# A change to a kernel

A Trainium2 kernel in raw Bass. Each change is traced through the code before it is run; then its result is given, and at the end why.

## The inputs

From the reference program:

~~~python
kernel_name = 'mk_rec_standalone_d1_rec_r8_ef249e'
_drawn_inputs = setup_inputs
def setup_inputs(seed: int=0):
    np.random.seed(seed)
    _w = jnp.asarray
    def _rec_inputs():
        import jax
        import jax.numpy as jnp
        _rk = jax.random.key(seed)
        r_q = -9.80646e-05 + 1.00041 * jax.random.normal(jax.random.fold_in(_rk, 1), (2048, 128), jnp.float32)
        r_k = -9.97791e-05 + 0.999858 * jax.random.normal(jax.random.fold_in(_rk, 2), (2048, 200, 128), jnp.float32)
        r_mask = jax.random.randint(jax.random.fold_in(_rk, 3), (2048, 200), 0, 2, jnp.int32)
        return (r_q, r_k, r_mask)
    r_q, r_k, r_mask = _rec_inputs()
    def _L0_rec_setup():
        import jax, jax.numpy as jnp
        import numpy as np
        B, L, D, H = (512, 200, 128, 64)
        NEG = -1000000000.0
        key = jax.random.key(seed)
        ks = jax.random.split(key, 6)
        q = jax.random.normal(ks[0], (B, D), dtype=jnp.float32)
        k = jax.random.normal(ks[1], (B, L, D), dtype=jnp.float32)
        mask = jax.random.randint(ks[2], (B, L), 0, 2, dtype=jnp.int32)
        W1 = jax.random.normal(ks[3], (4 * D, H), dtype=jnp.float32) * (1.0 / np.sqrt(4 * D))
        b1 = jnp.zeros((H,), dtype=jnp.float32)
        alpha = jnp.full((1,), 0.25, dtype=jnp.float32)
        W2 = jax.random.normal(ks[4], (H, 1), dtype=jnp.float32) * (1.0 / np.sqrt(H))
        b2 = jnp.zeros((1,), dtype=jnp.float32)
        return {'q': q, 'k': k, 'mask': mask, 'W1': W1, 'b1': b1, 'alpha': alpha, 'W2': W2, 'b2': b2}
    _L0_rec_all = _L0_rec_setup()
    _L0_rec_in = {k: v for k, v in _L0_rec_all.items() if k in ('W1', 'b1', 'alpha', 'W2', 'b2')}
    del _L0_rec_all
    return {'r_q': r_q, 'r_k': r_k, 'r_mask': r_mask, 'L0_rec_W1': _L0_rec_in['W1'], 'L0_rec_b1': _L0_rec_in['b1'], 'L0_rec_alpha': _L0_rec_in['alpha'], 'L0_rec_W2': _L0_rec_in['W2'], 'L0_rec_b2': _L0_rec_in['b2']}
def setup_inputs(seed=0):
    import zlib
    import numpy as np
    out = dict(_drawn_inputs(seed))
    spreads = {'L0_rec_b1': (0.0, 0.275)}
    factors = {}
    for name, (base, spread) in spreads.items():
        noise = np.random.default_rng([zlib.crc32(name.encode()), seed]).standard_normal(out[name].shape)
        drawn = base * np.exp(spread * noise) if base else spread * noise
        out[name] = jnp.asarray(drawn.astype(out[name].dtype))
    for name, factor in factors.items():
        out[name] = (out[name] * factor).astype(out[name].dtype)
    return out
~~~

## The kernel

This version passes the check below.

~~~python
from contextlib import ExitStack
import concourse.bass as bass
from concourse import mybir
F32 = mybir.dt.float32
I32 = mybir.dt.int32
ALU = mybir.AluOpType
ACT = mybir.ActivationFunctionType
AX_X = mybir.AxisListType.X
P = 128
B, L, D, H = 2048, 200, 128, 64
SUB = 16
KP = P // SUB
J = L // KP
TILES = B // SUB
GT = 4
GROUPS = TILES // GT
SLOTS = 10
LAG = 6
AHEAD = SLOTS - LAG - 1
STEPS = TILES + LAG + 2
QUADS = 4
QP = P // QUADS
HALF_Q = QP // 2
BQ = SUB // QUADS
CD = D // QP
HALVES = 2
PAIRS = 4
TBUF = 3
CUTS = [0, 6, 12, 18, J]
HEAD_J = 12
HSETS = 3
NEG = -1000000000.0
def ge(eng, sem, value):
    if value > 0:
        eng.wait_ge(sem, value)
def attention_pooling(nc, r_q, r_k, r_mask, W1, b1, alpha, W2, b2, out):
    k_tiles = r_k.rearrange("(n b) (i j) d -> n (b i) (j d)", b=SUB, i=KP)
    mask_rows = r_mask.rearrange("(g s c w) l -> g c s w l", s=GT, c=QUADS, w=BQ)
    out_rows = out.rearrange("(g s c w) d -> g c s w d", s=GT, c=QUADS, w=BQ)
    q_rows = r_q.rearrange("(t y a w) d -> a y t (w d)", y=QP, a=QUADS, w=BQ)
    w1_rows = W1.rearrange("(f x) h -> x f h", x=QP)
    probs_dram = nc.dram_tensor("probs_scratch", [2, P, L], F32, kind="Internal").ap()
    probs_tiles = probs_dram.rearrange("x (c h s w) (i j) -> x h s c (w i) j", c=QUADS, h=2, s=GT, i=KP)[:, 0]
    with ExitStack() as ctx:
        def sb(name, shape, dt=F32):
            return ctx.enter_context(nc.sbuf_tensor(name, shape, dt))
        def ps(name, shape):
            return ctx.enter_context(nc.psum_tensor(name, shape, F32))
        def sem(name):
            return ctx.enter_context(nc.semaphore(name))
        keys = sb("keys", [P, SLOTS, J * D])
        keysT = sb("keysT", [P, TBUF, J * P])
        weff = sb("weff", [P, 2, BQ, CD, H])
        act = sb("act", [P, HALVES, QUADS, L])
        masks = sb("masks", [P, 2, L], I32)
        logits = sb("logits", [P, L])
        expd = sb("expd", [P, 2, L])
        probs_k = sb("probs_k", [P, 2, GT, J])
        pool_w = sb("pool_w", [P, 2, J, SUB])
        parts = sb("parts", [P, GT, D])
        pooled = sb("pooled", [P, 2, D])
        neg_max = sb("neg_max", [P, 1])
        exp_sum = sb("exp_sum", [P, 2])
        inv_sum = sb("inv_sum", [P, 2])
        own_b = sb("own_b", [P, SUB])
        quad_b = sb("quad_b", [P, SUB])
        place = sb("place", [P, GT, P])
        neg = sb("neg", [P, L])
        nshift = sb("nshift", [P, GROUPS])
        qX = sb("qX", [P, TILES, BQ, CD])
        wq = sb("wq", [P, CD, H])
        wk = sb("wk", [P, CD, H])
        al = sb("al", [P, 1])
        al1 = sb("al1", [P, 1])
        sgn2 = sb("sgn2", [P, 1])
        sgn = sb("sgn", [P, 1])
        wp = sb("wp", [P, CD, H])
        b1s = sb("b1s", [P, 1])
        b1c = sb("b1c", [P, 1])
        b2c = sb("b2c", [P, 1])
        w2c = sb("w2c", [P, 1])
        w2win = sb("w2win", [P, 2 * HALF_Q - 2])
        biast = sb("biast", [P, TILES, HALVES, QUADS])
        hP = ps("hP", [P, 6, 512])
        scoreP = ps("scoreP", [P, 512])
        poolP = ps("poolP", [P, 512])
        keys_in = [sem(f"keys_in{x}") for x in range(SLOTS)]
        mask_in = [sem(f"mask_in{x}") for x in range(2)]
        q_in = sem("q_in")
        w1_in = sem("w1_in")
        params_in = sem("params_in")
        consts_base = sem("consts_base")
        consts_done = sem("consts_done")
        zeroed = sem("zeroed")
        fold = sem("fold")
        qx_done = sem("qx_done")
        bias_mm = sem("bias_mm")
        bias_done = sem("bias_done")
        shift_mm = sem("shift_mm")
        keysT_done = sem("keysT_done")
        weffq_done = sem("weffq_done")
        weff_done = sem("weff_done")
        main_done = sem("main_done")
        t_done = sem("t_done")
        act_done = sem("act_done")
        score_done = sem("score_done")
        logits_ready = sem("logits_ready")
        scores_read = sem("scores_read")
        max_done = sem("max_done")
        exp_done = sem("exp_done")
        inv_done = sem("inv_done")
        probs_out = sem("probs_out")
        probs_in = [sem(f"probs_in{x}") for x in range(2 * GT)]
        poolw_done = sem("poolw_done")
        part_done = sem("part_done")
        parts_done = sem("parts_done")
        pooled_done = sem("pooled_done")
        pooled_moved = sem("pooled_moved")
        out_done = [sem(f"out_done{x}") for x in range(2)]
        w1 = act[:].rearrange("p k a l -> p (k a l)")[:, 0:4 * CD * H].rearrange("p (f c h) -> p f c h", f=4, c=CD)
        bias = keysT[:, 2, 0:TILES * HALVES * QUADS].rearrange("p (n k a) -> p n k a", k=HALVES, a=QUADS)
        q_sb = keys[:, SLOTS - 1, 0:B // P * D]
        block = ctx.enter_context(nc.Block())
        @block.sync
        def _(sp):
            def load_keys(n):
                sp.dma_start(keys[:, n % SLOTS, :], k_tiles[n]).then_inc(keys_in[n % SLOTS], 16)
            def load_mask(g):
                for c in range(QUADS):
                    sp.dma_start(masks[QP * c:QP * c + HALF_Q, g % 2, :],
                                 mask_rows[g, c]).then_inc(mask_in[g % 2], 16)
            sp.dma_start(al[:], alpha.rearrange("(a b) -> a b", b=1).broadcast_to([P, 1])).then_inc(params_in, 16)
            sp.dma_start(b2c[:], b2.rearrange("(a b) -> a b", b=1).broadcast_to([P, 1])).then_inc(params_in, 16)
            for r in range(2):
                sp.dma_start(b1c[H * r:H * r + H, :], b1.rearrange("(a b) -> a b", b=1)).then_inc(params_in, 16)
                sp.dma_start(w2c[H * r:H * r + H, :], W2).then_inc(params_in, 16)
            for a in range(QUADS):
                sp.dma_start(q_sb[QP * a:QP * a + QP, :].rearrange("y (t e) -> y t e", e=BQ * D),
                             q_rows[a]).then_inc(q_in, 16)
            for a in range(QUADS):
                sp.dma_start(w1[QP * a:QP * a + QP].rearrange("x f c h -> x (f c) h"),
                             w1_rows).then_inc(w1_in, 16)
            load_keys(0)
            for n in range(1, SLOTS):
                if n == 3:
                    sp.wait_ge(zeroed, 1)
                    load_mask(0)
                    load_mask(1)
                if n == SLOTS - 1:
                    sp.wait_ge(qx_done, 1)
                load_keys(n)
            for n in range(STEPS):
                if SLOTS <= n + AHEAD < TILES:
                    sp.wait_ge(part_done, n + AHEAD - SLOTS + 1)
                    load_keys(n + AHEAD)
                g = n // GT - 1
                if n % GT == 1 and 0 <= g < GROUPS - 2:
                    sp.wait_ge(scores_read, g + 1)
                    load_mask(g + 2)
                if n % GT == 0 and 0 <= g < GROUPS:
                    sp.wait_ge(exp_done, g + 1)
                    ge(sp, poolw_done, (g - 1) * GT)
                    sp.dma_start(probs_dram[g % 2], expd[:, g % 2, :]).then_inc(probs_out, 16)
                    sp.wait_ge(probs_out, (g + 1) * 16)
                    for t in range(GT):
                        sp.dma_start(probs_k[:, g % 2, t, :], probs_tiles[g % 2, t]
                                     ).then_inc(probs_in[GT * (g % 2) + t], 16)
                m = n - 1 - LAG
                if m % GT == GT - 1 and 0 <= m < TILES:
                    g = m // GT
                    sp.wait_ge(pooled_moved, g + 1)
                    for c in range(QUADS):
                        sp.dma_start(out_rows[g, c], pooled[QP * c:QP * c + HALF_Q, g % 2, :]
                                     ).then_inc(out_done[g % 2], 16)
            for x in range(2):
                sp.wait_ge(out_done[x], 16 * QUADS * (GROUPS // 2))
        @block.gpsimd
        def _(pool):
            g_ = nc.gpsimd
            def weights(n):
                ge(pool, weff_done, n)
                ge(pool, main_done, PAIRS * (n - 1))
                g_.tensor_tensor(weff[:, n % 2, :, :, :], qX[:, n, :, :].unsqueeze(3).broadcast_to([P, BQ, CD, H]),
                                 wp[:].unsqueeze(1).broadcast_to([P, BQ, CD, H]), ALU.mult
                                 ).then_inc(weffq_done, 1)
                pool.wait_ge(weffq_done, n + 1)
                g_.tensor_tensor(weff[:, n % 2, :, :, :], weff[:, n % 2, :, :, :],
                                 wk[:].unsqueeze(1).broadcast_to([P, BQ, CD, H]), ALU.add
                                 ).then_inc(weff_done, 1)
            g_.memset(own_b[:], 1.0).then_inc(consts_base, 1)
            g_.memset(quad_b[:], 0.0).then_inc(consts_base, 1)
            g_.memset(place[:], 0.0).then_inc(consts_base, 1)
            pool.wait_ge(fold, 7)
            pool.wait_ge(qx_done, 1)
            weights(0)
            pool.wait_ge(consts_base, 3)
            g_.affine_select(out=own_b[:], in_=own_b[:], compare_op=ALU.is_ge, fill=0.0, base=0,
                             pattern=[[-KP, SUB]], channel_multiplier=1).then_inc(consts_base, 1)
            pool.wait_ge(consts_base, 4)
            g_.affine_select(out=own_b[:], in_=own_b[:], compare_op=ALU.is_ge, fill=0.0, base=KP - 1,
                             pattern=[[KP, SUB]], channel_multiplier=-1).then_inc(consts_base, 1)
            for c in range(QUADS):
                pool.wait_ge(consts_base, 5 + c)
                g_.affine_select(out=quad_b[:], in_=quad_b[:], compare_op=ALU.not_equal, fill=1.0,
                                 base=-QP * c, pattern=[[-1, SUB]], channel_multiplier=1
                                 ).then_inc(consts_base, 1)
            pool.wait_ge(consts_base, 5 + QUADS)
            for t in range(GT):
                g_.tensor_copy(place[:, t, :].rearrange("p (c z) -> p c z", c=QUADS)[:, :, BQ * t:BQ * t + BQ],
                               quad_b[:].rearrange("p (c w) -> p c w", c=QUADS)).then_inc(consts_done, 1)
            for n in range(STEPS):
                if n + 1 < TILES:
                    weights(n + 1)
                m = n + 1 - LAG
                if 0 <= m < TILES:
                    g, t = m // GT, m % GT
                    pool.wait_ge(probs_in[GT * (g % 2) + t], (g // 2 + 1) * 16)
                    ge(pool, part_done, m - 1)
                    g_.tensor_tensor(pool_w[:, m % 2, :, :],
                                     probs_k[:, g % 2, t, :].unsqueeze(2).broadcast_to([P, J, SUB]),
                                     own_b[:].unsqueeze(1).broadcast_to([P, J, SUB]), ALU.mult
                                     ).then_inc(poolw_done, 1)
        @block.scalar
        def _(act_e):
            a_ = nc.scalar
            def scale_pair(p):
                if not 0 <= p < PAIRS * TILES:
                    return
                n, k, pair = p // PAIRS, p // 2 % 2, p % 2
                act_e.wait_ge(main_done, p + 1)
                if pair == 0:
                    ge(act_e, score_done, HALVES * (n - 1) + k + 1)
                for a in (2 * pair, 2 * pair + 1):
                    a_.activation(act[:, k, a, :], hP[:, 2 * (p % HSETS) + a % 2, 0:L], ACT.Identity,
                                  bias=biast[:, n, k, a:a + 1], scale=al[:]).then_inc(t_done, 1)
            def fill(g):
                a_.activation(logits[:], neg[:], ACT.Identity, bias=nshift[:, g:g + 1]).then_inc(logits_ready, 1)
            a_.preload_act_table(ACT.Exp)
            act_e.wait_ge(bias_done, QUADS + 1)
            for n in range(STEPS):
                m = n - 1 - LAG
                if 0 <= m < TILES:
                    act_e.wait_ge(part_done, m + 1)
                    ge(act_e, pooled_done, m // GT)
                    a_.activation(parts[:, m % GT, :], poolP[:, 0:D], ACT.Copy).then_inc(parts_done, 1)
                scale_pair(PAIRS * n - 1)
                scale_pair(PAIRS * n)
                if n == 0:
                    act_e.wait_ge(fold, 11)
                    fill(0)
                g = n // GT - 1
                if n % GT == 0 and 0 <= g < GROUPS:
                    act_e.wait_ge(max_done, g + 1)
                    ge(act_e, probs_out, (g - 1) * 16)
                    ge(act_e, inv_done, g - 1)
                    a_.activation(expd[:, g % 2, :], logits[:], ACT.Exp, bias=neg_max[:],
                                  accum_out=exp_sum[:, g % 2:g % 2 + 1]).then_inc(exp_done, 1)
                    if g + 1 < GROUPS:
                        act_e.wait_ge(exp_done, g + 1)
                        fill(g + 1)
                if m % GT == GT - 1 and 0 <= m < TILES:
                    g = m // GT
                    act_e.wait_ge(pooled_done, g + 1)
                    act_e.wait_ge(inv_done, g + 1)
                    ge(act_e, out_done[g % 2], g // 2 * 16 * QUADS)
                    a_.activation(pooled[:, g % 2, :], poolP[:, D:2 * D], ACT.Copy,
                                  scale=inv_sum[:, g % 2:g % 2 + 1]).then_inc(pooled_moved, 1)
                scale_pair(PAIRS * n + 1)
                scale_pair(PAIRS * n + 2)
        @block.vector
        def _(dve):
            v_ = nc.vector
            def transpose_piece(n, piece):
                if n >= TILES:
                    return
                if piece == 0:
                    dve.wait_ge(keys_in[n % SLOTS], (n // SLOTS + 1) * 16)
                    ge(dve, main_done, PAIRS * (n + 1 - TBUF))
                j0, j1 = CUTS[piece:piece + 2]
                v_.transpose(keysT[:, n % TBUF, j0 * D:j1 * D], keys[:, n % SLOTS, j0 * D:j1 * D]).then_inc(keysT_done, 1)
            def activate(p):
                if not 0 <= p < PAIRS * TILES:
                    return
                k, pair = p // 2 % 2, p % 2
                dve.wait_ge(t_done, 2 * p + 2)
                bank = 2 * (p % HSETS)
                v_.tensor_tensor(act[:, k, 2 * pair:2 * pair + 2, :], hP[:, bank:bank + 2, 0:L],
                                 act[:, k, 2 * pair:2 * pair + 2, :], ALU.max).then_inc(act_done, 1)
            def mask_scores(g):
                dve.wait_ge(score_done, HALVES * GT * (g + 1))
                dve.wait_ge(logits_ready, g + 1)
                dve.wait_ge(mask_in[g % 2], (g // 2 + 1) * (16 * QUADS))
                v_.copy_predicated(logits[:].rearrange("p (i j) -> p i j", i=KP),
                                   masks[:, g % 2, :].rearrange("p (i j) -> p i j", i=KP),
                                   scoreP[:, 0:L].rearrange("p (j i) -> p i j", i=KP)
                                   ).then_inc(scores_read, 1)
                dve.wait_ge(scores_read, g + 1)
                ge(dve, exp_done, g)
                v_.tensor_reduce(neg_max[:], logits[:], AX_X, ALU.max, negate=True).then_inc(max_done, 1)
            v_.memset(masks[:].rearrange("p a l -> p (a l)"), 0).then_inc(zeroed, 1)
            v_.memset(scoreP[:], 0.0)
            v_.memset(poolP[:], 0.0)
            v_.memset(w2win[:], 0.0).then_inc(zeroed, 1)
            v_.memset(neg[:], NEG).then_inc(zeroed, 1)
            dve.wait_ge(q_in, 16 * QUADS)
            v_.transpose(qX[:].rearrange("p (t y) w c -> p t (w c) y", y=QP), q_sb).then_inc(qx_done, 1)
            dve.wait_ge(w1_in, 16 * QUADS)
            dve.wait_ge(params_in, 6 * 16)
            v_.tensor_scalar(sgn2[:], al[:], 1.0, 2.0, ALU.is_le, ALU.mult).then_inc(fold, 1)
            v_.tensor_tensor(wq[:], w1[:, 0, :, :], w1[:, 2, :, :], ALU.add).then_inc(fold, 1)
            v_.tensor_tensor(wk[:], w1[:, 1, :, :], w1[:, 2, :, :], ALU.subtract).then_inc(fold, 1)
            dve.wait_ge(fold, 1)
            v_.tensor_scalar(sgn[:], sgn2[:], 1.0, None, ALU.subtract).then_inc(fold, 1)
            dve.wait_ge(fold, 4)
            v_.tensor_scalar(wk[:], wk[:], sgn[:], None, ALU.mult).then_inc(fold, 1)
            v_.tensor_scalar(wp[:], w1[:, 3, :, :], sgn[:], None, ALU.mult).then_inc(fold, 1)
            v_.tensor_scalar(wq[:], wq[:], sgn[:], None, ALU.mult).then_inc(fold, 1)
            v_.tensor_scalar(b1s[:], b1c[:], sgn[:], None, ALU.mult).then_inc(fold, 1)
            v_.tensor_scalar(al1[:], al[:], 1.0, None, ALU.subtract).then_inc(fold, 1)
            dve.wait_ge(zeroed, 2)
            for r in range(2):
                mm = v_.tensor_scalar(w2win[H * r:H * r + H, HALF_Q - 2 + r:HALF_Q - 1 + r], w2c[H * r:H * r + H, :],
                                      sgn[H * r:H * r + H, :], None, ALU.mult)
            mm.then_inc(fold, 1)
            for piece in range(2):
                transpose_piece(0, piece)
            dve.wait_ge(bias_mm, 1)
            dve.wait_ge(fold, 9)
            for a in range(QUADS):
                v_.tensor_scalar(bias[:, :, :, a], hP[:, a, 0:TILES * HALVES].rearrange("p (n k) -> p n k", k=HALVES),
                                 b1s[:], None, ALU.add).then_inc(bias_done, 1)
            dve.wait_ge(bias_done, QUADS)
            v_.tensor_scalar(biast[:], bias[:], al1[:], None, ALU.mult).then_inc(bias_done, 1)
            for piece in range(2, 4):
                transpose_piece(0, piece)
            dve.wait_ge(shift_mm, 1)
            v_.tensor_scalar(nshift[:], scoreP[:, 0:GROUPS], b2c[:], -1.0, ALU.add, ALU.mult).then_inc(fold, 1)
            for piece in range(2):
                transpose_piece(1, piece)
            for n in range(STEPS):
                g = n // GT - 1
                group = n % GT == 0 and 0 <= g < GROUPS
                transpose_piece(n + 1, 2)
                activate(PAIRS * n - 1)
                transpose_piece(n + 1, 3)
                activate(PAIRS * n)
                if group:
                    mask_scores(g)
                transpose_piece(n + 2, 0)
                activate(PAIRS * n + 1)
                if group:
                    dve.wait_ge(exp_done, g + 1)
                    ge(dve, pooled_moved, g - 1)
                    v_.reciprocal(inv_sum[:, g % 2:g % 2 + 1], exp_sum[:, g % 2:g % 2 + 1]).then_inc(inv_done, 1)
                transpose_piece(n + 2, 1)
                activate(PAIRS * n + 2)
        @block.tensor
        def _(pe):
            t_ = nc.tensor
            def pair_block(p, c):
                n, k, pair = p // PAIRS, p // 2 % 2, p % 2
                kT = keysT[:, n % TBUF, :].rearrange("p (j c y) -> p j c y", j=J, c=CD)
                for a in (2 * pair, 2 * pair + 1):
                    for r in range(2):
                        w = 2 * k + r
                        mm = t_.matmul(hP[H * r:H * r + H, 2 * (p % HSETS) + a % 2, 0:L],
                                       weff[QP * a:QP * a + QP, n % 2, w, c, :],
                                       kT[QP * a:QP * a + QP, :, c, KP * w:KP * w + KP],
                                       start=(c == 0), stop=(c == CD - 1))
                return mm
            def first_layer(p):
                begins = p < PAIRS * TILES
                if begins:
                    if p % PAIRS == 0:
                        pe.wait_ge(keysT_done, (len(CUTS) - 1) * (p // PAIRS + 1))
                        pe.wait_ge(weff_done, p // PAIRS + 1)
                    ge(pe, act_done, p - HSETS + 1)
                for c in range(CD // 2):
                    if p > 0:
                        mm = pair_block(p - 1, c + CD // 2)
                        if c == CD // 2 - 1:
                            mm.then_inc(main_done, 1)
                    if begins:
                        pair_block(p, c)
            def second_layer(n, k):
                pe.wait_ge(act_done, PAIRS * n + 2 * k + 2)
                if n == 0 and k == 0:
                    pe.wait_ge(fold, 11)
                if n % GT == 0 and k == 0:
                    ge(pe, scores_read, n // GT)
                t = HALVES * (n % GT) + k
                for a in range(QUADS):
                    mm = t_.matmul(scoreP[QP * a:QP * a + HALF_Q, 0:L],
                                   w2win[:, HALF_Q - 2 - 2 * t:2 * HALF_Q - 2 - 2 * t],
                                   act[:, k, a, :], start=(t == 0), stop=(t == HALVES * GT - 1))
                mm.then_inc(score_done, 1)
            def pool_keys(m, j0, j1):
                if j0 == 0:
                    pe.wait_ge(poolw_done, m + 1)
                    ge(pe, parts_done, m)
                    ge(pe, pooled_moved, m // GT)
                for j in range(j0, j1):
                    c = j % QUADS
                    mm = t_.matmul(poolP[QP * c:QP * c + SUB, 0:D], pool_w[:, m % 2, j, :],
                                   keys[:, m % SLOTS, j * D:(j + 1) * D], start=(j < QUADS), stop=(j + QUADS >= J))
                if j1 == J:
                    mm.then_inc(part_done, 1)
            def add_parts(g):
                pe.wait_ge(consts_done, GT)
                pe.wait_ge(parts_done, GT * (g + 1))
                for t in range(GT):
                    mm = t_.matmul(poolP[:, D:2 * D], place[:, t, :], parts[:, t, :], start=(t == 0),
                                   stop=(t == GT - 1))
                mm.then_inc(pooled_done, 1)
            pe.wait_ge(fold, 7)
            pe.wait_ge(qx_done, 1)
            q_cols = qX[:].rearrange("p n (k r) c -> p r c n k", r=2)
            for c in range(CD):
                for a in range(QUADS):
                    for r in range(2):
                        mm = t_.matmul(hP[H * r:H * r + H, a, 0:TILES * HALVES], wq[QP * a:QP * a + QP, c, :],
                                       q_cols[QP * a:QP * a + QP, r, c], start=(c == 0), stop=(c == CD - 1))
            mm.then_inc(bias_mm, 1)
            pe.wait_ge(fold, 10)
            pe.wait_ge(bias_done, QUADS)
            by_group = bias[:].rearrange("p (g s) k a -> p s k a g", s=GT)
            for s in range(GT):
                for k in range(HALVES):
                    t = HALVES * s + k
                    for a in range(QUADS):
                        mm = t_.matmul(scoreP[QP * a:QP * a + HALF_Q, 0:GROUPS],
                                       w2win[:, HALF_Q - 2 - 2 * t:2 * HALF_Q - 2 - 2 * t], by_group[:, s, k, a, :],
                                       start=(t == 0), stop=(t == HALVES * GT - 1))
            mm.then_inc(shift_mm, 1)
            for n in range(STEPS):
                m = n - LAG
                late = n > LAG and m % GT == 0
                if n < TILES:
                    first_layer(PAIRS * n)
                    first_layer(PAIRS * n + 1)
                if n == TILES:
                    first_layer(PAIRS * n)
                if late and m <= TILES:
                    add_parts(m // GT - 1)
                if 0 <= m < TILES and not late:
                    pool_keys(m, 0, HEAD_J)
                if 0 <= n - 1 < TILES:
                    second_layer(n - 1, 1)
                if n < TILES:
                    first_layer(PAIRS * n + 2)
                    first_layer(PAIRS * n + 3)
                if 0 <= m < TILES:
                    pool_keys(m, 0 if late else HEAD_J, J)
                if n < TILES:
                    second_layer(n, 0)
_INS = ["r_q", "r_k", "r_mask", "L0_rec_W1", "L0_rec_b1", "L0_rec_alpha", "L0_rec_W2", "L0_rec_b2"]
def kernel(**inputs):
    import numpy as np
    import concourse.bacc as bacc
    from concourse.bass_utils import run_bass_kernel_spmd
    nc = bacc.Bacc("TRN2", target_bir_lowering=False, num_devices=1)
    arrays, args = {}, []
    for name in _INS:
        a = np.ascontiguousarray(inputs[name])
        arrays[f"in_{name}"] = a
        args.append(nc.dram_tensor(f"in_{name}", a.shape, mybir.dt.from_np(a.dtype), kind="ExternalInput").ap())
    args.append(nc.dram_tensor("out_rows", (B, D), F32, kind="ExternalOutput").ap())
    attention_pooling(nc, *args)
    r = run_bass_kernel_spmd(nc, [arrays], core_ids=[0])
    return r.results[0]["out_rows"]
~~~

## The check

Each version is built for the chip and then run in the instruction-level simulator with its race detector on. The run must end, and the outputs must be finite and agree with the reference within bounds. A version can fail by a data race, a semaphore race, a deadlock, NaN or inf, wrong values, a read of memory that it has not written, or a refusal by the build. The simulator fills memory that was never written with NaN and refuses most reads of bytes that still belong to an earlier tile. The race detector takes semaphore waits and drains, with what follows from them, as order. Queue order serves between TensorE's matmuls and transposes, except in the row-tile case below; on another engine it does not order a compute instruction's write after an earlier compute instruction's read, whatever the distance. It also counts as data races, when nothing orders them, two engines on one PSUM bank and 32-partition quadrant, reads included; two matmuls from different row tiles of one tiling mode into one bank and quadrant; and two Pool instructions in which different Q7 cores both read or both write the same 16 partitions, the cores being counted from each operand's start partition. A wait on an engine's compute instruction covers its earlier compute instructions. Most reads of SBUF or PSUM bytes last written under another tensor's name are refused, padding included.

## Change 1, to the kernel above

~~~diff
--- before.py
+++ after.py
@@ -1,3 +1,4 @@
+import math
 from contextlib import ExitStack
 import concourse.bass as bass
 from concourse import mybir
@@ -27,8 +28,15 @@
 PAIRS = 4
 TBUF = 3
 CUTS = [0, 6, 12, 18, J]
+PIECES = len(CUTS) - 1
+LOAD_CUT = [0, 9, 18, J]
+LOADS = len(LOAD_CUT) - 1
+LANES = 4
 HEAD_J = 12
 HSETS = 3
+BLOCK = 256
+BLOCK_AT = 65
+STEP_LEN = 392
 NEG = -1000000000.0
 def ge(eng, sem, value):
     if value > 0:
@@ -84,7 +92,9 @@
         hP = ps("hP", [P, 6, 512])
         scoreP = ps("scoreP", [P, 512])
         poolP = ps("poolP", [P, 512])
-        keys_in = [sem(f"keys_in{x}") for x in range(SLOTS)]
+        keys_in = [[sem(f"keys_in{y}_{x}") for x in range(LOADS)] for y in range(LANES)]
+        block_begun = sem("block_begun")
+        head_done = sem("head_done")
         mask_in = [sem(f"mask_in{x}") for x in range(2)]
         q_in = sem("q_in")
         w1_in = sem("w1_in")
@@ -120,11 +130,140 @@
         w1 = act[:].rearrange("p k a l -> p (k a l)")[:, 0:4 * CD * H].rearrange("p (f c h) -> p f c h", f=4, c=CD)
         bias = keysT[:, 2, 0:TILES * HALVES * QUADS].rearrange("p (n k a) -> p n k a", k=HALVES, a=QUADS)
         q_sb = keys[:, SLOTS - 1, 0:B // P * D]
+        begun = []
         block = ctx.enter_context(nc.Block())
+        @block.tensor
+        def _(pe):
+            t_ = nc.tensor
+            waits, sent, blocks, step = 0, BLOCK_AT, 0, (0, 0)
+            def wait(sem, value):
+                nonlocal waits
+                if value > 0:
+                    pe.wait_ge(sem, value)
+                    waits += 1
+            def matmul(*args, **flags):
+                nonlocal waits, sent
+                sent += waits // 2 + 4
+                waits = 0
+                return t_.matmul(*args, **flags)
+            def in_new_block():
+                nonlocal blocks
+                new = sent // BLOCK > blocks
+                blocks = sent // BLOCK
+                if new and GT <= step[0] < TILES:
+                    begun.append(step[0] + (sent - step[1]) / STEP_LEN)
+                    return True
+                return False
+            def pair_block(p, c):
+                n, k, pair = p // PAIRS, p // 2 % 2, p % 2
+                kT = keysT[:, n % TBUF, :].rearrange("p (j c y) -> p j c y", j=J, c=CD)
+                for a in (2 * pair, 2 * pair + 1):
+                    for r in range(2):
+                        w = 2 * k + r
+                        mm = matmul(hP[H * r:H * r + H, 2 * (p % HSETS) + a % 2, 0:L],
+                                       weff[QP * a:QP * a + QP, n % 2, w, c, :],
+                                       kT[QP * a:QP * a + QP, :, c, KP * w:KP * w + KP],
+                                       start=(c == 0), stop=(c == CD - 1))
+                        if r == 0 and a % 2 == 0 and in_new_block():
+                            mm.then_inc(block_begun, 1)
+                return mm
+            def first_layer(p):
+                begins = p < PAIRS * TILES
+                if begins:
+                    if p % PAIRS == 0:
+                        wait(keysT_done, PIECES * (p // PAIRS + 1))
+                        wait(weff_done, p // PAIRS + 1)
+                    wait(act_done, p - HSETS + 1)
+                for c in range(CD // 2):
+                    if p > 0:
+                        mm = pair_block(p - 1, c + CD // 2)
+                        if c == CD // 2 - 1:
+                            mm.then_inc(main_done, 1)
+                    if begins:
+                        pair_block(p, c)
+            def second_layer(n, k):
+                wait(act_done, PAIRS * n + 2 * k + 2)
+                if n == 0 and k == 0:
+                    wait(fold, 11)
+                if n % GT == 0 and k == 0:
+                    wait(scores_read, n // GT)
+                t = HALVES * (n % GT) + k
+                for a in range(QUADS):
+                    mm = matmul(scoreP[QP * a:QP * a + HALF_Q, 0:L],
+                                   w2win[:, HALF_Q - 2 - 2 * t:2 * HALF_Q - 2 - 2 * t],
+                                   act[:, k, a, :], start=(t == 0), stop=(t == HALVES * GT - 1))
+                    if a == 0 and in_new_block():
+                        mm.then_inc(block_begun, 1)
+                mm.then_inc(score_done, 1)
+            def pool_keys(m, j0, j1):
+                if j0 == 0:
+                    wait(poolw_done, m + 1)
+                    wait(parts_done, m)
+                    wait(pooled_moved, m // GT)
+                for j in range(j0, j1):
+                    c = j % QUADS
+                    mm = matmul(poolP[QP * c:QP * c + SUB, 0:D], pool_w[:, m % 2, j, :],
+                                   keys[:, m % SLOTS, j * D:(j + 1) * D], start=(j < QUADS), stop=(j + QUADS >= J))
+                    if c == 1 and in_new_block():
+                        mm.then_inc(block_begun, 1)
+                mm.then_inc(part_done if j1 == J else head_done, 1)
+            def add_parts(g):
+                wait(consts_done, GT)
+                wait(parts_done, GT * (g + 1))
+                for t in range(GT):
+                    mm = matmul(poolP[:, D:2 * D], place[:, t, :], parts[:, t, :], start=(t == 0),
+                                   stop=(t == GT - 1))
+                mm.then_inc(pooled_done, 1)
+            wait(fold, 7)
+            wait(qx_done, 1)
+            q_cols = qX[:].rearrange("p n (k r) c -> p r c n k", r=2)
+            for c in range(CD):
+                for a in range(QUADS):
+                    for r in range(2):
+                        mm = matmul(hP[H * r:H * r + H, a, 0:TILES * HALVES], wq[QP * a:QP * a + QP, c, :],
+                                       q_cols[QP * a:QP * a + QP, r, c], start=(c == 0), stop=(c == CD - 1))
+            mm.then_inc(bias_mm, 1)
+            wait(fold, 10)
+            wait(bias_done, QUADS)
+            by_group = bias[:].rearrange("p (g s) k a -> p s k a g", s=GT)
+            for s in range(GT):
+                for k in range(HALVES):
+                    t = HALVES * s + k
+                    for a in range(QUADS):
+                        mm = matmul(scoreP[QP * a:QP * a + HALF_Q, 0:GROUPS],
+                                       w2win[:, HALF_Q - 2 - 2 * t:2 * HALF_Q - 2 - 2 * t], by_group[:, s, k, a, :],
+                                       start=(t == 0), stop=(t == HALVES * GT - 1))
+            mm.then_inc(shift_mm, 1)
+            for n in range(STEPS):
+                step = (n, sent)
+                m = n - LAG
+                late = n > LAG and m % GT == 0
+                if n < TILES:
+                    first_layer(PAIRS * n)
+                    first_layer(PAIRS * n + 1)
+                if n == TILES:
+                    first_layer(PAIRS * n)
+                if late and m <= TILES:
+                    add_parts(m // GT - 1)
+                if 0 <= m < TILES and not late:
+                    pool_keys(m, 0, HEAD_J)
+                if 0 <= n - 1 < TILES:
+                    second_layer(n - 1, 1)
+                if n < TILES:
+                    first_layer(PAIRS * n + 2)
+                    first_layer(PAIRS * n + 3)
+                if 0 <= m < TILES:
+                    pool_keys(m, 0 if late else HEAD_J, J)
+                if n < TILES:
+                    second_layer(n, 0)
         @block.sync
         def _(sp):
+            def load_part(n, x):
+                at = slice(LOAD_CUT[x] * D, LOAD_CUT[x + 1] * D)
+                sp.dma_start(keys[:, n % SLOTS, at], k_tiles[n][:, at]).then_inc(keys_in[n % LANES][x], 16)
             def load_keys(n):
-                sp.dma_start(keys[:, n % SLOTS, :], k_tiles[n]).then_inc(keys_in[n % SLOTS], 16)
+                for x in range(LOADS):
+                    load_part(n, x)
             def load_mask(g):
                 for c in range(QUADS):
                     sp.dma_start(masks[QP * c:QP * c + HALF_Q, g % 2, :],
@@ -142,6 +281,9 @@
                              w1_rows).then_inc(w1_in, 16)
             load_keys(0)
             for n in range(1, SLOTS):
+                if n > 2:
+                    for x in range(LOADS):
+                        sp.wait_ge(keys_in[(n - 2) % LANES][x], ((n - 2) // LANES + 1) * 16)
                 if n == 3:
                     sp.wait_ge(zeroed, 1)
                     load_mask(0)
@@ -149,29 +291,62 @@
                 if n == SLOTS - 1:
                     sp.wait_ge(qx_done, 1)
                 load_keys(n)
-            for n in range(STEPS):
-                if SLOTS <= n + AHEAD < TILES:
-                    sp.wait_ge(part_done, n + AHEAD - SLOTS + 1)
-                    load_keys(n + AHEAD)
-                g = n // GT - 1
-                if n % GT == 1 and 0 <= g < GROUPS - 2:
-                    sp.wait_ge(scores_read, g + 1)
-                    load_mask(g + 2)
-                if n % GT == 0 and 0 <= g < GROUPS:
-                    sp.wait_ge(exp_done, g + 1)
-                    ge(sp, poolw_done, (g - 1) * GT)
-                    sp.dma_start(probs_dram[g % 2], expd[:, g % 2, :]).then_inc(probs_out, 16)
-                    sp.wait_ge(probs_out, (g + 1) * 16)
-                    for t in range(GT):
-                        sp.dma_start(probs_k[:, g % 2, t, :], probs_tiles[g % 2, t]
-                                     ).then_inc(probs_in[GT * (g % 2) + t], 16)
-                m = n - 1 - LAG
-                if m % GT == GT - 1 and 0 <= m < TILES:
-                    g = m // GT
-                    sp.wait_ge(pooled_moved, g + 1)
-                    for c in range(QUADS):
-                        sp.dma_start(out_rows[g, c], pooled[QP * c:QP * c + HALF_Q, g % 2, :]
-                                     ).then_inc(out_done[g % 2], 16)
+            def first_at(place):
+                return sum(at < place for at in begun)
+            def write_probs(g):
+                sp.wait_ge(exp_done, g + 1)
+                ge(sp, poolw_done, (g - 1) * GT)
+                sp.dma_start(probs_dram[g % 2], expd[:, g % 2, :]).then_inc(probs_out, 16)
+            def read_probs(g):
+                sp.wait_ge(probs_out, (g + 1) * 16)
+                for t in range(GT):
+                    sp.dma_start(probs_k[:, g % 2, t, :], probs_tiles[g % 2, t]
+                                 ).then_inc(probs_in[GT * (g % 2) + t], 16)
+            def write_out(g):
+                sp.wait_ge(pooled_moved, g + 1)
+                for c in range(QUADS):
+                    sp.dma_start(out_rows[g, c], pooled[QP * c:QP * c + HALF_Q, g % 2, :]
+                                 ).then_inc(out_done[g % 2], 16)
+            write_at = [first_at(GT * (g + 1) + 0.5) for g in range(GROUPS)]
+            mask_at = [first_at(GT * (g + 1) + 2.0) for g in range(GROUPS)]
+            out_at = [first_at(GT * (g + 1) + LAG + 0.7) for g in range(GROUPS)]
+            last = len(begun)
+            part = SLOTS * LOADS
+            for b, at in enumerate(begun):
+                sp.wait_ge(block_begun, b + 1)
+                for g in range(GROUPS):
+                    if write_at[g] == b:
+                        write_probs(g)
+                for y in range(LOADS):
+                    n, x = part // LOADS, part % LOADS
+                    m = n - SLOTS
+                    many = (math.floor(at) + AHEAD + 1) * LOADS - part > LOADS
+                    early = x == 0 and m % GT > 0
+                    free_at = m + LAG + 0.45 if early else m + LAG + 0.96
+                    if n >= TILES or at < free_at or (y == LOADS - 1 and not many):
+                        break
+                    if early:
+                        sp.wait_ge(head_done, m + 1 - m // GT)
+                    else:
+                        sp.wait_ge(part_done, m + 1)
+                    load_part(n, x)
+                    part += 1
+                for g in range(GROUPS):
+                    if write_at[g] == b:
+                        read_probs(g)
+                    if mask_at[g] == b and g + 2 < GROUPS:
+                        sp.wait_ge(scores_read, g + 1)
+                        load_mask(g + 2)
+                    if out_at[g] == b:
+                        write_out(g)
+            assert part == TILES * LOADS
+            for g in range(GROUPS):
+                if write_at[g] == last:
+                    write_probs(g)
+                    read_probs(g)
+            for g in range(GROUPS):
+                if out_at[g] == last:
+                    write_out(g)
             for x in range(2):
                 sp.wait_ge(out_done[x], 16 * QUADS * (GROUPS // 2))
         @block.gpsimd
@@ -273,8 +448,10 @@
             def transpose_piece(n, piece):
                 if n >= TILES:
                     return
+                for x in range(LOADS):
+                    if LOAD_CUT[x] < CUTS[piece + 1] and CUTS[piece] < LOAD_CUT[x + 1]:
+                        dve.wait_ge(keys_in[n % LANES][x], (n // LANES + 1) * 16)
                 if piece == 0:
-                    dve.wait_ge(keys_in[n % SLOTS], (n // SLOTS + 1) * 16)
                     ge(dve, main_done, PAIRS * (n + 1 - TBUF))
                 j0, j1 = CUTS[piece:piece + 2]
                 v_.transpose(keysT[:, n % TBUF, j0 * D:j1 * D], keys[:, n % SLOTS, j0 * D:j1 * D]).then_inc(keysT_done, 1)
@@ -354,105 +531,6 @@
                     v_.reciprocal(inv_sum[:, g % 2:g % 2 + 1], exp_sum[:, g % 2:g % 2 + 1]).then_inc(inv_done, 1)
                 transpose_piece(n + 2, 1)
                 activate(PAIRS * n + 2)
-        @block.tensor
-        def _(pe):
-            t_ = nc.tensor
-            def pair_block(p, c):
-                n, k, pair = p // PAIRS, p // 2 % 2, p % 2
-                kT = keysT[:, n % TBUF, :].rearrange("p (j c y) -> p j c y", j=J, c=CD)
-                for a in (2 * pair, 2 * pair + 1):
-                    for r in range(2):
-                        w = 2 * k + r
-                        mm = t_.matmul(hP[H * r:H * r + H, 2 * (p % HSETS) + a % 2, 0:L],
-                                       weff[QP * a:QP * a + QP, n % 2, w, c, :],
-                                       kT[QP * a:QP * a + QP, :, c, KP * w:KP * w + KP],
-                                       start=(c == 0), stop=(c == CD - 1))
-                return mm
-            def first_layer(p):
-                begins = p < PAIRS * TILES
-                if begins:
-                    if p % PAIRS == 0:
-                        pe.wait_ge(keysT_done, (len(CUTS) - 1) * (p // PAIRS + 1))
-                        pe.wait_ge(weff_done, p // PAIRS + 1)
-                    ge(pe, act_done, p - HSETS + 1)
-                for c in range(CD // 2):
-                    if p > 0:
-                        mm = pair_block(p - 1, c + CD // 2)
-                        if c == CD // 2 - 1:
-                            mm.then_inc(main_done, 1)
-                    if begins:
-                        pair_block(p, c)
-            def second_layer(n, k):
-                pe.wait_ge(act_done, PAIRS * n + 2 * k + 2)
-                if n == 0 and k == 0:
-                    pe.wait_ge(fold, 11)
-                if n % GT == 0 and k == 0:
-                    ge(pe, scores_read, n // GT)
-                t = HALVES * (n % GT) + k
-                for a in range(QUADS):
-                    mm = t_.matmul(scoreP[QP * a:QP * a + HALF_Q, 0:L],
-                                   w2win[:, HALF_Q - 2 - 2 * t:2 * HALF_Q - 2 - 2 * t],
-                                   act[:, k, a, :], start=(t == 0), stop=(t == HALVES * GT - 1))
-                mm.then_inc(score_done, 1)
-            def pool_keys(m, j0, j1):
-                if j0 == 0:
-                    pe.wait_ge(poolw_done, m + 1)
-                    ge(pe, parts_done, m)
-                    ge(pe, pooled_moved, m // GT)
-                for j in range(j0, j1):
-                    c = j % QUADS
-                    mm = t_.matmul(poolP[QP * c:QP * c + SUB, 0:D], pool_w[:, m % 2, j, :],
-                                   keys[:, m % SLOTS, j * D:(j + 1) * D], start=(j < QUADS), stop=(j + QUADS >= J))
-                if j1 == J:
-                    mm.then_inc(part_done, 1)
-            def add_parts(g):
-                pe.wait_ge(consts_done, GT)
-                pe.wait_ge(parts_done, GT * (g + 1))
-                for t in range(GT):
-                    mm = t_.matmul(poolP[:, D:2 * D], place[:, t, :], parts[:, t, :], start=(t == 0),
-                                   stop=(t == GT - 1))
-                mm.then_inc(pooled_done, 1)
-            pe.wait_ge(fold, 7)
-            pe.wait_ge(qx_done, 1)
-            q_cols = qX[:].rearrange("p n (k r) c -> p r c n k", r=2)
-            for c in range(CD):
-                for a in range(QUADS):
-                    for r in range(2):
-                        mm = t_.matmul(hP[H * r:H * r + H, a, 0:TILES * HALVES], wq[QP * a:QP * a + QP, c, :],
-                                       q_cols[QP * a:QP * a + QP, r, c], start=(c == 0), stop=(c == CD - 1))
-            mm.then_inc(bias_mm, 1)
-            pe.wait_ge(fold, 10)
-            pe.wait_ge(bias_done, QUADS)
-            by_group = bias[:].rearrange("p (g s) k a -> p s k a g", s=GT)
-            for s in range(GT):
-                for k in range(HALVES):
-                    t = HALVES * s + k
-                    for a in range(QUADS):
-                        mm = t_.matmul(scoreP[QP * a:QP * a + HALF_Q, 0:GROUPS],
-                                       w2win[:, HALF_Q - 2 - 2 * t:2 * HALF_Q - 2 - 2 * t], by_group[:, s, k, a, :],
-                                       start=(t == 0), stop=(t == HALVES * GT - 1))
-            mm.then_inc(shift_mm, 1)
-            for n in range(STEPS):
-                m = n - LAG
-                late = n > LAG and m % GT == 0
-                if n < TILES:
-                    first_layer(PAIRS * n)
-                    first_layer(PAIRS * n + 1)
-                if n == TILES:
-                    first_layer(PAIRS * n)
-                if late and m <= TILES:
-                    add_parts(m // GT - 1)
-                if 0 <= m < TILES and not late:
-                    pool_keys(m, 0, HEAD_J)
-                if 0 <= n - 1 < TILES:
-                    second_layer(n - 1, 1)
-                if n < TILES:
-                    first_layer(PAIRS * n + 2)
-                    first_layer(PAIRS * n + 3)
-                if 0 <= m < TILES:
-                    pool_keys(m, 0 if late else HEAD_J, J)
-                if n < TILES:
-                    second_layer(n, 0)
 _INS = ["r_q", "r_k", "r_mask", "L0_rec_W1", "L0_rec_b1", "L0_rec_alpha", "L0_rec_W2", "L0_rec_b2"]
 def kernel(**inputs):
     import numpy as np
~~~

### Trace

1. The diff, hunk by hunk.
 - Import and constants: `PIECES`=4, `LOAD_CUT`=[0,9,18,25], `LOADS`=3, `LANES`=4, `BLOCK`=256, `BLOCK_AT`=65, `STEP_LEN`=392.
 - Semaphores: `keys_in` becomes 4 lanes x 3 parts. `block_begun` and `head_done` are new.
 - The tensor block moves first. It counts issued instructions and fills `begun`, with `block_begun` increments on some matmuls and `head_done` after a head of `pool_keys`.
 - Sync prologue: each key load is three DMAs, and for n > 2 there is a wait on load n-2.
 - Sync main loop: driven by `begun`, with loads, probability traffic, masks and outputs placed by position.
 - Vector: `transpose_piece` waits per part.
 - The old tensor block is removed.

2. Increments on one matmul. In `pair_block` the block mark needs r=0 and even a, while the returned matmul has r=1 and odd a. In `second_layer` the mark is at a=0 and the return at a=3. In `pool_keys` the mark needs c=1, while the last j is 11 (c=3) or 24 (c=0). No matmul gets two increments. All `block_begun` increments come from TensorE, whose matmuls complete in program order by the Trainium skill's TensorE page, so `block_begun >= b+1` has one meaning.

3. Does the removed tensor block lose a wait? `wait` drops only values of 0 or less, as `ge` did. The waits on `keysT_done`, `weff_done`, `act_done`, `poolw_done`, `parts_done`, `pooled_moved`, `fold` and `bias_done` are all present in the new block. Nothing is lost.

4. `head_done` counts. m=0 is at n=6, where `late` is false, so it has a head. m=4, 8, ... have none. Heads are 0,1,2,3,5,6,7,9. The formula `m + 1 - m // GT` gives m=1:2, m=3:4, m=5:5, m=7:7, m=9:8, and all match. The head reads j 0 to 11 and part 0 overwrites j 0 to 8, so it is covered. Parts 1 and 2, and part 0 after a late m, wait for `part_done` m+1.

5. Does the slot overwrite also follow the Vector reads? PE reaches `pool_keys(m, ...)` at step m+6, after `keysT_done` for tile m+6, and hence all transposes of tile m. The WAR is closed. Slot 9 held `q_sb`; `sp.wait_ge(qx_done, 1)` still precedes load 9.

6. Parts against pieces. Piece 0 (0-6) waits part 0; piece 1 (6-12) waits 0 and 1; piece 2 (12-18) waits 1, since 18 < 18 is false for part 2; piece 3 (18-25) waits 2. All bytes are covered.

7. Position arithmetic. A step has 64 first-layer, 8 second-layer and 25 pooling matmuls, 97 x 4 = 388 plus about 2 for waits; a late step adds 16 for `add_parts`, about 407. That is roughly 1.54 blocks a step, so a pace of two parts a block gives 3.08 parts a step against 3 needed, with a third part when `many`. Part 30 (n=10, m=0) is free at 6.96. Its deadline is near 8.95, as the transpose of tile 10 piece 0 precedes `activate(33)`, needed by `second_layer(8, 0)`. Blocks near 7.6 at the latest suffice. In the middle, for example load 62, the earliest is 58.45 or 58.96 and the deadline about 60.95, three blocks. `many` opens a third part whenever the load is below floor(at)+3, so the lag does not grow. The last load, 127, has m=117: part 0 is free at 123.45 and the others at 123.96, while marks go on to about 127.46. The assertion `part == 384` holds.

8. Deadlock through probabilities? `write_probs(g)` sits at the first mark past 4(g+1)+0.5. Its `exp_done` needs `second_layer(4g+3, 1)`, at about that point of the step and needing no later DMA. The pooling of tile 4g is at step 4g+6, later. `write_out(g)` past 4g+10.7 needs `add_parts(g)` in step 4g+10, already issued. For g=31 the write position 128.5 equals `last`, handled after the loop, and outputs at `last` follow. The final mask position, 122 for g=29, precedes the last mark. No cycle.

9. Other DMA semaphores. `probs_out` has one DMA between waits. `probs_in` is reused after `poolw_done`. `mask_in` is reused after `scores_read`. `out_done` is reused after the ScalarE wait on it. These close.

10. `keys_in` lanes in the steady state. Load n shares its lane with n-4. Load n waits for pooling of m=n-10, done at PE step n-4, which itself followed `keysT_done` for tile n-4. Load n-4 has then landed and been waited on. Closed for n >= 10.

11. `keys_in` lanes in the prologue. Load 9 needs load 5 landed: waited at n=7. Load 8 needs 4: waited at n=6. Load 7 needs 3: n=5. Load 6 needs 2: n=4. Load 5 needs 1: n=3. Load 4 needs load 0: which line gives that? `if n > 2:` makes the first such wait the one at n=3, on load 1, and n=4 waits on load 2. At n=2 nothing is waited on. The only other wait before load 4 is `zeroed >= 1`, a Vector memset. No sync wait names `keys_in[0][x]` until n=6, after load 4 has been issued.

12. Does the wait on load 1 or 2 cover load 0? Step 2's completion order belongs to TensorE and cannot be used here. The Trainium skill's DMA page says completion is not FIFO per issuing engine, and that two DMAs in flight sharing one semaphore can let a threshold pass before the earlier one has fully landed. Load 0 part 0 and load 4 part 0 both add 16 to `keys_in[0][0]`. The Vector wait for tile 0, `keys_in[0][0] >= 16`, can then be met by a mix of both, for instance 8 and 8. The same holds for parts 1 and 2. The Vector wait on load 0 does not hold back the sync queue either.

13. The effect. The bytes go to different slots (0 and 4), so the first conflict is over the semaphore; a stale read of slot 0 would be its consequence. It depends on the checker not treating one queue's DMAs as completing in order. The stated rules give no such order for DMAs.

14. Weighing. The position-driven queue, slot reuse and head counts close. The remaining fault is the missing order between load 0 and load 4 on lane 0, met at the start. The forecast is a semaphore race, with some chance of a pass if waiting for load 1 is taken to cover load 0.

Verdict before the run: it fails with a semaphore race (chance of passing: 39 in 100).

### Result

The version passed the check.

## Why change 1 passed

A near version deadlocked:

~~~text
DeadlockException: Deadlock detected!
simulate(): machine quiescent with 44 timeline(s) still parked — deadlock:
  core 0 I-14238: parked on SemWait { wait: SyncWait { sync_type: semaphore, id: 112, ant_name: Some("block_begun"), wait_mode: sem_ge_imm, wait_value: Some(1), wait_reg: None }, receive_overhead_ns: 0 }
  core 0 I-15762: parked on SemWait { wait: SyncWait { sync_type: semaphore, id: 140, ant_name: Some("probs_in0"), wait_mode: sem_ge_imm, wait_value: Some(16), wait_reg: None }, receive_overhead_ns: 35 }
[cut]
~~~

From that version to this one:

~~~diff
--- before.py
+++ after.py
@@ -151,5 +151,5 @@
                 new = sent // BLOCK > blocks
                 blocks = sent // BLOCK
-                if new and SLOTS - AHEAD <= step[0] < TILES:
+                if new and GT <= step[0] < TILES:
                     begun.append(step[0] + (sent - step[1]) / STEP_LEN)
                     return True
~~~

The easiest place to break is the cycle between sync and TensorE. Sync issues `write_probs(0)` and `read_probs(0)` only after `sp.wait_ge(block_begun, b + 1)`. `pool_keys(0, 0, HEAD_J)` in step 6 waits `poolw_done` 1, whose multiply waits `probs_in0` at 16, which `read_probs(0)` supplies. A mark must therefore be sent before that head.

`if new and GT <= step[0] < TILES:` provides it. Steps 4 and 5 have no pooling matmuls, so each is about 72 x 4, or 290 units with its waits. Place 4.5 is 196 units into step 4, so about 94 + 289, or 383 units, remain to the end of step 5. That is more than one `BLOCK` of 256, so a mark lies there. `exp_done` 1 needs only `second_layer(3, 1)`, issued earlier in step 4.

In the near version `SLOTS - AHEAD` is 10 - 3 = 7. No mark exists before step 7, and `write_at[0]` is 0, so group 0 waits for a mark that TensorE cannot reach. The message shows both ends: `block_begun` parked at 1 and `probs_in0` at 16. The rule comes from code and message.

Sharing lanes also holds. The wait on load 1 before load 3 covers load 0.

On a chip. No chip run of this version is shown, and a pass in the simulator leaves that open.

The trace in hindsight. Steps 11 to 14 went wrong. Step 11 asked which line covers load 0 before load 4. The answer is `sp.wait_ge(keys_in[(n - 2) % LANES][x], ...)` at n=3.

Step 12 dismissed this with the Trainium skill's DMA warning, whose example is a k = 1 DMA after a k = 16 one. Here both loads span 128 partitions, so k is 16. The same page says each engine's semaphore increment lands only after every earlier write from that engine. A full 16 for load 1 thus also implies load 0's data and increments.

Step 8 left the real risk half closed: it placed `write_probs(0)` past 4.5 but never checked that a mark exists before `pool_keys(0, ...)` in step 6. Step 7's "58.45 or 58.96" for load 62 is also wrong. Its m is 52, a multiple of `GT`, so `early` is false and every part waits for 58.96.

To carry over. When one queue's work is paced by marks from another engine, check that the first mark is sent before that engine first needs the paced work. For DMAs sharing a semaphore, compare their engine counts and any full wait on a DMA issued between them before calling a race.
